# A change to a kernel

A Trainium2 kernel in raw Bass. Each change is traced through the code before it is run; then its result is given, and at the end why.

## The inputs

The reference program's inputs, by name, type and shape:

~~~text
x: float32 [32, 256, 128]
adj: float32 [32, 256, 256]
L0_gnn_epsilon: float32 []
L0_gnn_W1: float32 [128, 512]
L0_gnn_b1: float32 [512]
L0_gnn_rms_weight: float32 [512]
L0_gnn_W2: float32 [512, 128]
L0_gnn_b2: float32 [128]
L0_ffn_W_gat: float32 [128, 16]
L0_ffn_att_src: float32 [4, 4]
L0_ffn_att_dst: float32 [4, 4]
L0_ffn_b_gat: float32 [16]
L0_ffn_ln_gamma: float32 [16]
L0_ffn_ln_beta: float32 [16]
L0_ffn_W1: float32 [4, 128, 256]
L0_ffn_b1: float32 [4, 256]
L0_ffn_W2: float32 [4, 256, 128]
L0_ffn_b2: float32 [4, 128]
L0_ffn_edge_index: int32 [2, 524288]
~~~

## The kernel

This version passes the check below. Parts that the changes do not touch are left out, as marked.

~~~python
from contextlib import ExitStack
import concourse.bass as bass
from concourse import mybir
P = 128
GRAPHS, NODES, D = 32, 256, 128
H = 512
M = GRAPHS * NODES
TILES = M // P
EXPERTS, HEADS, F = 4, 4, 256
HK = HEADS * EXPERTS
EDGES = 524288
ECOLS = EDGES // P
ETILES = ECOLS + TILES
QUARTER = ECOLS // 4
ROW = 2 * HEADS + HK
OWN = M // P
SEG, KEEP1, REAL1, GROUP2, KEEP2, SENT = 128, 56, 24, 4, 56, 320
LIST, WINDOW = 480, 16
BKEYS = P * WINDOW
SEG_B, KEEP_B1, GROUP_B2, KEEP_B2, OWNED = 128, 40, 4, 104, 384
CHUNKS = OWNED // P
BATCH = 16
K_REAL, K_FAR = 2048, 1 << 23
FARCOLS = (ECOLS // SEG) * KEEP1
FB = 14
ACC = HEADS + HK
LN_EPS, RMS_EPS = 1e-5, 1e-6
LOW = -1e30
HC = H // P
FC = EXPERTS * F // P
GROUP, PAIR = 2 * P, 2
ARENA = 8 * OWNED * 2 + OWNED * ROW + 12 * OWNED
GROUPS = M // GROUP
KEPT = GROUPS // 4
EO = EXPERTS * D
BLOCK, SLOTS = 3, 4
BLOCKS = (GROUPS - KEPT) // BLOCK
VECTOR_BLOCKS = BLOCKS - 1
def build(nc, x, adj, eps, W1, b1, rms_w, W2, b2, W_gat, att_src, att_dst, b_gat, ln_g, ln_b,
          We1, be1, We2, be2, edges, out):
    fp32, i32, bf16 = mybir.dt.float32, mybir.dt.int32, mybir.dt.bfloat16
    ALU, ACT, AX = mybir.AluOpType, mybir.ActivationFunctionType, mybir.AxisListType
    ctx = ExitStack()
    with ctx:
        def sb(name, shape, dt=fp32):
            return ctx.enter_context(nc.sbuf_tensor("sb_" + name, shape, dt))
        def pb(name, shape, dt=fp32):
            return ctx.enter_context(nc.psum_tensor("ps_" + name, shape, dt))
        def sem(name):
            return ctx.enter_context(nc.semaphore(name))
        table = nc.dram_tensor("table", [M + 1, ROW], fp32, kind="Internal").ap()
        state = nc.dram_tensor("state", [M + 1, ROW], fp32, kind="Internal").ap()
        ident = sb("ident", [P, P])
# ... lines 54 to 68 left out
        we1 = sb("we1", [P, EXPERTS, F])
        be1_c = sb("be1_c", [P, FC])
        we2 = sb("we2", [P, FC, D])
        be2_r = sb("be2_r", [P, EO])
        xs = sb("xs", [P, TILES, D])
        x2nT = sb("x2nT", [P, M])
        outputs = nc.dram_tensor("outputs", [(GROUPS - KEPT) * P, PAIR * EO], fp32, kind="Internal").ap()
        lists = nc.dram_tensor("lists", [P * LIST, 1], i32, kind="Internal").ap()
        arena = sb("arena", [P, ARENA])
        def region(at):
            def take(shape, dt=fp32):
                n = 1
                for k in shape:
                    n *= k
                words = n if dt in (fp32, i32) else (n + 1) // 2
                t = arena[:, take.at:take.at + words]
                take.at += words
                assert take.at <= ARENA, take.at
                t = t if dt == fp32 else t.bitcast(dt)
                letters = "abcd"[:len(shape)]
                if len(shape) > 1:
                    t = t.rearrange(f"p ({' '.join(letters)}) -> p {' '.join(letters)}",
                                    **{c: k for c, k in zip(letters[1:], shape[1:])})
                return t
            take.at = at
            return take
        src = x2nT[:, 0:ECOLS].bitcast(i32)
        dst = x2nT[:, ECOLS:2 * ECOLS].bitcast(i32)
        take = region(0)
# ... lines 98 to 110 left out
        take = region(shared)
# ... lines 112 to 118 left out
        take = region(keys_at + ECOLS)
# ... lines 120 to 123 left out
        take = region(0)
# ... lines 125 to 129 left out
        idxT = take([OWNED], i32)
        dloT = take([OWNED], bf16)
# ... lines 132 to 134 left out
        bw = take([8, OWNED])
        def parts_in(at):
            return region(at)([CHUNKS, BATCH, 3, ROW], bf16)
        part_words = CHUNKS * BATCH * 3 * ROW // 2
        parts = [parts_in(parts_at), parts_in(parts_at + part_words), parts_in(8 * OWNED)]
        hot_over_terms = region(0)([CHUNKS, OWN, BATCH], bf16)
        take = region(0)
        blev1 = take([BKEYS // SEG_B, KEEP_B1])
        blev2 = take([BKEYS // SEG_B // GROUP_B2 * KEEP_B2 + OWN])
        take = region(0)
        srcs = take([ETILES], i32)
        dsts = take([ETILES], i32)
        take = region(0)
        hh = [take([FC, GROUP]) for _ in range(2)]
        eo = take([2, PAIR, EO])
        assert take.at <= 2 * 8 * OWNED
        eo_back = region(ARENA - SLOTS * BLOCK * PAIR * EO)([SLOTS, BLOCK * PAIR, EO])
        eo_kept = x2nT[:, :].rearrange("p (t c) -> p t c", c=EO)
        iota_lo = sb("iota_lo", [P, P, FB], bf16)
        far_lo = sb("far_lo", [P, FARCOLS], bf16)
        far_hi = sb("far_hi", [P, FARCOLS], bf16)
# ... lines 156 to 188 left out
        late = sb("late", [P, 2 * TILES * (ROW + HK)])
# ... lines 190 to 194 left out
        counted = late[:, 2 * FARCOLS:2 * FARCOLS + QUARTER]
        far_i = late[:, FARCOLS:2 * FARCOLS].bitcast(i32)
        bk = late[:, FARCOLS:FARCOLS + BKEYS]
        half_block = P * FB // 2
        hot_lo = [late[:, k * half_block:(k + 1) * half_block].bitcast(bf16).rearrange("p (n c) -> p n c", c=FB) for k in range(2)]
        hot_hi = [late[:, (4 + k) * half_block // 2:(5 + k) * half_block // 2].bitcast(bf16).rearrange("p (n c) -> p n c", c=FB)
                  for k in range(2)]
# ... lines 202 to 213 left out
        bank_T = ps_four[:, 0, :]
        bank_A = ps_four[:, 1, :]
        bank_O = ps_four[:, 2, :]
        bank_S = ps_four[:, 3, :]
# ... lines 218 to 221 left out
        ps_B = bank_O[:, 2 * D:2 * D + 2 * ROW]
        ps_F = bank_O[:, 0:TILES]
        ps_R, ps_X = bank_S[:, 0:NODES], bank_S[:, NODES:2 * NODES]
        halfH = [ps_H[:, k, 2 * j:2 * j + 2, :].rearrange("p a b -> p (a b)") for k in range(2) for j in range(2)]
        sums = [ps_H[:, :, :, :].rearrange("p a b n -> p (a b n)").rearrange("p (g w) -> p g w", g=4), ps_four[:, :, :]]
        banks = [bank_T[:, :], bank_A[:, :]] + halfH + [bank_O[:, :], bank_S[:, :]]
        names = ["valid_ready", "valid_counted", "prep", "sorted_", "sent_ready", "owners_ready", "above_counted", "above_in_psum", "windows_ready", "list_pad", "iotas", "hot_built",
# ... lines 229 to 235 left out
                 "x2nT_in_psum", "x2nT_ready", "tb_in_psum", "tb_ready", "weights", "const_a", "wcat_ready",
                 "state_init", "pool_const", "edges_loaded", "edges_ready", "sorted_over", "idx_ready", "dstf_ready",
                 "eq_ready", "as_in_psum", "mnew_ready", "ee_ready", "vals_ready", "sum_in_psum", "newrow_ready",
                 "setup_chain", "edge_chain", "gate_chain", "comb_chain", "ln1_stats", "ln1_mv", "ln2_stats",
                 "ln2_mv", "ms_ready", "newton", "root_ready", "rb_in_psum", "rb_ready", "gate_newton", "agg_in",
                 "gates_e", "gates_exp", "gates_ready", "hh_in_psum", "hh_ready", "eo_in_psum", "eo_used",
                 "combined", "others_combined", "sum_chain", "gated", "iota_done", "zero_done"]
# ... lines 243 to 249 left out
        eo_stored = [sem(f"eo_stored{p}") for p in range(2)]
# ... lines 251 to 255 left out
        out_g = outputs.rearrange("(g p) c -> g p c", p=P)
        out_b = outputs.rearrange("(b g p) c -> b p g c", g=BLOCK, p=P)
        tab_t = table[0:M, :].rearrange("(g u q) c -> g q u c", u=2, q=P)
        FIRST, LOOP_FROM, LOOP_TO, END = -2, 6, GRAPHS - 2, GRAPHS + 5
        def piped(eng, step):
            for i in range(FIRST, LOOP_FROM):
                step(i, i % 2)
            with eng.Fori(LOOP_FROM // 2, LOOP_TO // 2) as j:
                step(2 * j, 0)
                step(2 * j + 1, 1)
            for i in range(LOOP_TO, END):
                step(i, i % 2)
        def on(i, lag):
            return not isinstance(i, int) or 0 <= i - lag < GRAPHS
        def some(eng, semaphore, value, most=GRAPHS):
            if not isinstance(value, int):
                eng.wait_ge(semaphore, value)
            elif value > 0:
                eng.wait_ge(semaphore, value if most is None else min(value, most))
        def alone(eng):
            eng.wait_ge(s["pool_const"], 2)
        def half(i, p):
            return (i - p) // 2 if isinstance(i, int) else (i - p) >> 1
        def batch_rows(k):
            return rows.rearrange("p (c n) v -> p c n v", c=CHUNKS)[:, :, k * BATCH:(k + 1) * BATCH, :]
# ... lines 281 to 285 left out
        def _(sp):
# ... lines 287 to 291 left out
            for to, of in (
# ... lines 293 to 297 left out
                (we1[:, :, :], We1.rearrange("e d f -> d e f")),
                (be1_c[:, :], be1.rearrange("e (c p) -> p (e c)", p=P)),
                (we2[:, :, :], We2.rearrange("e (c p) d -> p (e c) d", p=P)),
                (be2_r[:, :], be2.rearrange("e d -> (e d)")[None, :].to_broadcast([P, EO])),
                (wcat[:, 2 * HEADS:ROW], W_gat),
                (att_r[:, 0, :], att_src.rearrange("h k -> (h k)")[None, :].to_broadcast([P, HK])),
                (att_r[:, 1, :], att_dst.rearrange("h k -> (h k)")[None, :].to_broadcast([P, HK])),
# ... lines 305 to 307 left out
            ):
                with nc.allow_non_contiguous_dma(reason="small constants"):
                    sp.dma_start(to, of).then_inc(s["weights"], 16)
                n += 1
            assert n == 16
            def step(i, p):
                q = 1 - p
                if on(i, -2):
                    some(sp, x_loaded[p], 16 * half(i + 2, p), None)
                    sp.dma_start(xs[:, bass.ds(2 * (i + 2), 2), :], x_t[bass.ds(i + 2, 1), :, :, :][0]).then_inc(x_loaded[p], 16)
                if on(i, -1):
                    some(sp, s["adjT_in_psum"], i)
                    sp.dma_start(adjs[:, q, :, :], adj_t[bass.ds(i + 1, 1), :, :, :][0]).then_inc(adj_loaded[q], 16)
                if on(i, 5):
                    sp.wait_ge(s["tb_ready"], i - 4)
                    sp.dma_start(tab_t[bass.ds(i - 5, 1), :, :, :][0], tb[:, q, :, :]).then_inc(tb_stored[q], 16)
            piped(sp, step)
            for p in range(2):
                sp.wait_ge(tb_stored[p], 16 * GRAPHS // 2)
            with nc.allow_non_contiguous_dma(reason="four columns of the table"):
                sp.dma_start(a_dst[:, :, :], table[0:M, HEADS:2 * HEADS].rearrange("(t q) c -> q t c", q=P)).then_inc(s["last_loaded"], 16)
            sp.dma_start(last_node[:, :], table[M - 1:M, :].to_broadcast([P, ROW])).then_inc(s["last_loaded"], 16)
            def ostore(g, p):
                sp.wait_ge(s["eo_used"], PAIR * g + PAIR)
                sp.dma_start(out_g[bass.ds(g, 1), :, :][0], eo[:, p, :, :].rearrange("p k c -> p (k c)")).then_inc(eo_stored[p], 16)
            with sp.Fori(0, (GROUPS - KEPT) // 2) as j:
                ostore(2 * j, 0)
                ostore(2 * j + 1, 1)
            sp.wait_ge(s["agg_out"], 8)
            sp.dma_start(agg[OWN:P, :, :], odd[:, :, :]).then_inc(s["odd_moved"], 16)
            sp.wait_ge(s["redo_ready"], 1)
            again = sp.value_load(redo[0:1, 0:1], min_val=0, max_val=1)
# ... lines 340 to 350 left out
            def rstore(g, n, signal):
                sp.dma_start(out_t[bass.ds(g, n), :, :, :].rearrange("g q u d -> q g u d"),
                             xs[:, bass.ds(PAIR * g, PAIR * n), :].rearrange("q (g u) d -> q g u d", g=n)).then_inc(signal, 16)
# ... lines 354 to 415 left out
                def gather(rows, source, column, signal):
                    pool.indirect_dma_start(rows[:, :], None, source, bass.IndirectOffsetOnAxis(ap=idx[:, column:column + 1], axis=0),
                                            bounds_check=last_row, oob_is_err=False).then_inc(signal, 16)
                def edge_tile(t, p):
                    done, indices = pool.to_reg(t + 1), pool.to_reg(2 * t + 2)
                    alone(pool)
                    pool.wait_ge(s["idx_ready"], indices)
                    gather(srow, table, 0, src_in[p])
                    gather(drow, table, 1, dst_in[p])
                    gather(strow, state, 1, state_in[p])
                    alone(pool)
                    pool.wait_ge(s["newrow_ready"], done)
                    pool.indirect_dma_start(state, bass.IndirectOffsetOnAxis(ap=sidx[:, 0:1], axis=0), newrow[:, :], None,
                                            bounds_check=last_row, oob_is_err=False).then_inc(row_stored[p], 16)
# ... lines 430 to 442 left out
        def _(pe):
# ... lines 444 to 514 left out
            nc.tensor.matmul(bank_S[:, 0:P], above[:, :], ident[:, :], start=True, stop=False)
            nc.tensor.matmul(bank_S[:, 0:P], ones[0:1, :], list_base[:, :], start=False, stop=True).then_inc(s["above_in_psum"], 1)
            piped(pe, step)
            for c in range(CHUNKS):
                pe.wait_ge(s["own_ready"], c + 1)
                for k in range(2):
                    last = nc.tensor.transpose(halfH[c][:, k * P:(k + 1) * P], bw[:, k, c * P:(c + 1) * P], ident[:, :])
                last.then_inc(s["idx_in_psum"], 1)
            obank = [bank_T[:, :], bank_A[:, :]]
            pe.wait_ge(s["idx_done"], CHUNKS)
            def experts(g, p, outs):
                def counts(b):
                    pe.wait_ge(s["hot_built"], 4 * g + b + 1)
                    for c in range(FB):
                        last = nc.tensor.matmul(ps_F, hot_lo[b % 2][:, :, c], hot_hi[b % 2][:, :, c],
                                                start=(isinstance(g, int) and g + b + c == 0),
                                                stop=(isinstance(g, int) and g == GROUPS - 1 and b == 3 and c == FB - 1))
                    last.then_inc(s["hot_used"], 1)
                more = not isinstance(g, int) or g < GROUPS
                for k in range(PAIR):
                    if more:
                        for e in (2 * k, 2 * k + 1):
                            some(pe, s["hh_ready"], 4 * g + e - 3, None)
                            for c in range(2):
                                last = nc.tensor.matmul(halfH[e][:, c * GROUP:(c + 1) * GROUP], we1[:, e, c * P:(c + 1) * P],
                                                        x2nT[:, bass.ds(g * GROUP, GROUP)], start=True, stop=True)
                            last.then_inc(s["hh_in_psum"], 1)
                        counts(2 * k)
                    if outs:
                        pe.wait_ge(s["hh_ready"], 4 * g)
                        some(pe, s["eo_used"], 2 * (g - 1) + k - 1, None)
                        for j in range(FC):
                            last = nc.tensor.matmul(obank[k][:, (j // 2) * D:(j // 2 + 1) * D], hh[1 - p][:, j, k * P:(k + 1) * P],
                                                    we2[:, j, :], start=(j % 2 == 0), stop=(j % 2 == 1))
                        last.then_inc(s["eo_in_psum"], 1)
                    if more:
                        counts(2 * k + 1)
            experts(0, 0, False)
            experts(1, 1, True)
            experts(2, 0, True)
            experts(3, 1, True)
            with pe.Fori(2, GROUPS // 2 - 1) as j:
                experts(2 * j, 0, True)
                experts(2 * j + 1, 1, True)
            experts(GROUPS - 2, 0, True)
            experts(GROUPS - 1, 1, True)
            experts(GROUPS, 0, True)
            pe.wait_ge(s["eo_used"], TILES)
            pe.wait_ge(s["far_added"], 1)
            pe.wait_ge(s["diff_ready"], 1)
            nc.tensor.matmul(bank_S[:, 0:1], ones[:, :], count[:, 3:4], start=True, stop=True).then_inc(s["total_in_psum"], 1)
            pe.wait_ge(s["redo_ready"], 1)
            pe.wait_ge(s["rows_in"], 16 * OWNED)
            pe.wait_ge(s["idx_done"], CHUNKS)
            for n in range(2 * HEADS):
                for c in range(CHUNKS):
# ... lines 571 to 593 left out
            with pe.If(again > 0):
                def edge_tile(t, p, j):
                    pe.wait_ge(s["dstf_ready"], t + 1)
                    pe.wait_ge(src_in[p], 16 * j + 16)
                    nc.tensor.matmul(bank_T[:, 0:P], dstf[:, 0:1].to_broadcast([P, P]), ident[:, :], start=True, stop=True)
                    for h in range(HEADS):
                        last = nc.tensor.matmul(halfH[0][:, h * P:(h + 1) * P], srow[:, h:h + 1].to_broadcast([P, P]),
                                                ident[:, :], start=True, stop=True)
                    last.then_inc(s["as_in_psum"], 1)
                    pe.wait_ge(s["vals_ready"], t + 1)
                    nc.tensor.matmul(bank_S[:, 0:ACC], eq[:, :], vals[:, :], start=True, stop=True).then_inc(s["sum_in_psum"], 1)
                with pe.Fori(0, ETILES // 2) as j:
                    edge_tile(2 * j, 0, j)
                    edge_tile(2 * j + 1, 1, j)
        @block.scalar
        def _(act):
# ... lines 610 to 622 left out
            act.wait_ge(s["list_pad"], 1)
            act.dma_start(lists.rearrange("(p c) one -> p (c one)", p=P), sent.bitcast(i32)).then_inc(s["lists_stored"], 16)
            act.wait_ge(s["above_in_psum"], 1)
            nc.scalar.activation(window_at[:, :], bank_S[:, 0:P], ACT.Identity, scale=0.5).then_inc(s["windows_ready"], 1)
            act.wait_ge(s["weights"], 16 * 16)
            act.wait_ge(s["pool_const"], 2)
            def step(i, p):
# ... lines 630 to 636 left out
                if on(i, 0):
                    act.wait_ge(s["aggT_in_psum"], i + 1)
                    some(act, s["h_in_psum"], i - 1)
                    nc.scalar.activation(aggT[:, p, :], ps_A, ACT.Identity).then_inc(s["aggT_ready"], 1)
                if on(i, 2):
                    act.wait_ge(s["rb_in_psum"], i - 1)
                    some(act, s["x2nT_in_psum"], i - 3)
                    some(act, s["u_ready"], i - 2)
                    nc.scalar.activation(rb[:, :], ps_R, ACT.Identity).then_inc(s["rb_ready"], 1)
                if on(i, 4):
                    act.wait_ge(s["x2nT_in_psum"], i - 3)
                    some(act, s["tb_in_psum"], i - 5)
                    nc.scalar.activation(x2nTc[:, p, :], ps_X, ACT.Identity)
                    nc.scalar.activation(x2nT[:, bass.ds((i - 4) * NODES, NODES)], ps_X,
                                         ACT.Identity).then_inc(s["x2nT_ready"], 1)
                if on(i, 2):
                    act.wait_ge(s["u_ready"], i - 1)
                    some(act, s["o_in_psum"], i - 3)
                    for c in range(HC):
                        last = nc.scalar.activation(ss[:, p, c, :], uu[:, p, c, :], ACT.Silu, scale=rms_c[:, c:c + 1])
                    last.then_inc(s["s_ready"], 1)
            piped(act, step)
            def experts(g, p):
                some(act, s["eo_in_psum"], 2 * g - 2, None)
                for e in range(EXPERTS):
                    act.wait_ge(s["hh_in_psum"], 4 * g + e + 1)
                    for c in range(2):
                        last = nc.scalar.activation(hh[p][:, 2 * e + c, :], halfH[e][:, c * GROUP:(c + 1) * GROUP], ACT.Gelu,
                                                    bias=be1_c[:, 2 * e + c:2 * e + c + 1])
                    last.then_inc(s["hh_ready"], 1)
            experts(0, 0)
            experts(1, 1)
            with act.Fori(1, GROUPS // 2) as j:
                experts(2 * j, 0)
                experts(2 * j + 1, 1)
            for n in range(8):
                act.wait_ge(s["terms_in_psum"], n + 1)
                nc.scalar.activation(terms[:, n, :], banks[n][:, 0:OWNED], ACT.Identity).then_inc(s["terms_ready"], 1)
            act.wait_ge(s["exp_in"], 1)
            nc.scalar.activation(terms[:, 0:HEADS, :], terms[:, 0:HEADS, :], ACT.Exp).then_inc(s["exp_done"], 1)
            for k in range(HEADS, 2 * HEADS):
                act.wait_ge(s["back_in_psum"], k + 1)
                nc.scalar.activation(rows[:, :, k], banks[k][:, 0:OWNED], ACT.Identity).then_inc(s["weights_back"], 1)
            for k in range(HEADS):
                nc.scalar.activation(rows[:, :, k], banks[k][:, 0:OWNED], ACT.Identity).then_inc(s["maxima_back"], 1)
            act.wait_ge(s["maxima_back"], HEADS)
            act.wait_ge(s["vals_made"], 1)
            def hi(k):
                if k >= 3:
                    act.wait_ge(s["agg_in_psum"], k - 2)
                nc.scalar.activation(parts[k % 3][:, :, :, 0, :], batch_rows(k), ACT.Identity).then_inc(s["hi_ready"], 1)
            hi(0)
            hi(1)
            for k in range(P // BATCH):
                act.wait_ge(s["rem_ready"], k + 1)
                nc.scalar.activation(parts[k % 3][:, :, :, 1, :], batch_rows(k), ACT.Identity).then_inc(s["mid_ready"], 1)
                if k + 2 < P // BATCH:
                    hi(k + 2)
# ... lines 695 to 717 left out
        def _(dve):
            V = nc.vector
            prep_n = [0]
            def plink(ins):
                prep_n[0] += 1
                ins.then_inc(s["prep"], 1)
                dve.wait_ge(s["prep"], prep_n[0])
# ... lines 725 to 740 left out
            def top(sources, outs, passes):
                for n in range(passes):
                    marks = []
                    for x_, o in zip(sources, outs):
                        V.max(o[:, 8 * n:8 * n + 8], x_).then_inc(s["sorted_"], 1)
                        sorts[0] += 1
                        marks.append(sorts[0])
                    for x_, o, mark in zip(sources, outs, marks):
                        dve.wait_ge(s["sorted_"], mark)
                        V.match_replace(x_, o[:, 8 * n:8 * n + 8], x_, 0.0).then_inc(s["sorted_"], 1)
                        sorts[0] += 1
                    dve.wait_ge(s["sorted_"], sorts[0])
            def take_keys(first, past):
                for g in range(0, ECOLS // SEG, 4):
                    top([keys[:, g + u, :] for u in range(4)], [lev1[:, g + u, first:past] for u in range(4)], (past - first) // 8)
# ... lines 756 to 769 left out
            setup = [0]
            def link1(ins):
                setup[0] += 1
                ins.then_inc(s["setup_chain"], 1)
                dve.wait_ge(s["setup_chain"], setup[0])
            dve.wait_ge(s["weights"], 16 * 16)
            dve.wait_ge(s["pool_const"], 2)
# ... lines 777 to 781 left out
                V.reduce_sum(wcat[:, k * HEADS:(k + 1) * HEADS],
                             watt[:, k, :].rearrange("p (h k) -> p h k", h=HEADS), AX.X).then_inc(s["wcat_ready"], 1)
            link1(V.memset(var[:, :], 1.0))
            def link(name, value, ins):
                ins.then_inc(s[name], 1)
                dve.wait_ge(s[name], value)
            def mean_var(k, n, src, stats, mvs):
                for u in range(2):
                    last = V.bn_stats(stats[:, u, :], src[u])
                last.then_inc(s[f"{k}_stats"], 1)
                alone(dve)
                dve.wait_ge(s[f"{k}_stats"], n)
                for u in range(2):
                    last = V.bn_aggr(mvs[:, u, :], stats[:, u, :])
                last.then_inc(s[f"{k}_mv"], 1)
            def rsqrt(name, v, y, w, scratch, count, fillers=()):
                n, fillers = [0], list(fillers)
                def chain(ins):
                    n[0] += 1
                    ins.then_inc(s[name], 1)
                    if fillers:
                        fillers.pop(0)()
                    dve.wait_ge(s[name], count * NEWTON_LINKS + n[0])
# ... lines 805 to 815 left out
            NEWTON_LINKS = 10
            def tiles(g):
                return [xs[:, bass.ds(2 * g + u, 1), :].squeeze(1) for u in range(2)]
            def step(i, p):
                q = 1 - p
                peeled = isinstance(i, int)
                if on(i, 0):
                    dve.wait_ge(s["adjT_in_psum"], i + 1)
                    if peeled:
                        some(dve, s["aggT_in_psum"], i - 1)
                    V.tensor_tensor(adjT[:, p, :, :].rearrange("p a b -> p (a b)"), bank_T[:, :], epsI[:, :], ALU.add).then_inc(s["adjT_ready"], 1)
                if on(i, -1):
                    if peeled:
# ... lines 829 to 839 left out
                    def table_out():
                        dve.wait_ge(s["tb_in_psum"], i - 4)
                        some(dve, tb_stored[q], 16 * half(i - 5, q), None)
                        V.tensor_copy(tb[:, q, :, :], ps_B.rearrange("p (u c) -> p u c", u=2)).then_inc(s["tb_ready"], 1)
                    fillers.append(table_out)
                if on(i, -2):
                    def load_stats():
                        alone(dve)
                        dve.wait_ge(x_loaded[p], 16 * half(i + 2, p) + 16)
                        V.bn_stats(st[:, 0, :], tiles(i + 2)[0])
                    def aggregate():
                        alone(dve)
                        dve.wait_ge(s["ln1_stats"], i + 3)
                        V.bn_aggr(mv[:, p, 0, :], st[:, 0, :])
                    fillers += [load_stats,
                                lambda: V.bn_stats(st[:, 1, :], tiles(i + 2)[1]).then_inc(s["ln1_stats"], 1)]
# ... lines 856 to 895 left out
            def slink(ins):
                own_n[0] += 1
                ins.then_inc(s["own_prep"], 1)
                dve.wait_ge(s["own_prep"], own_n[0])
# ... lines 900 to 912 left out
            for c in range(CHUNKS):
# ... lines 914 to 922 left out
                V.tensor_copy(dlo[:, at], bi[:, at])
                V.tensor_tensor(index[:, at], index[:, at].bitcast(i32), tmp[:, at], ALU.add).then_inc(s["own_ready"], 1)
                dve.wait_ge(s["idx_in_psum"], c + 1)
                V.tensor_copy(dloT[:, at], halfH[c][:, P:2 * P])
                V.tensor_copy(idxT[:, at], halfH[c][:, 0:P]).then_inc(s["idx_done"], 1)
            slink(V.tensor_scalar(empty, own, 0.0, None, ALU.is_equal))
            V.reduce_sum(count[:, 0:1], empty, AX.X)
            slink(V.tensor_scalar(nself, self_, -1.0, 1.0, ALU.mult, ALU.add))
# ... lines 931 to 937 left out
            plink(V.tensor_copy(far_lo[:, :], far_i))
            plink(V.tensor_scalar(far_i, k1, 7, None, ALU.logical_shift_right))
            plink(V.tensor_scalar(far_hi[:, :], far_i, -float(K_FAR >> 7), None, ALU.add))
            obank = [bank_T[:, :], bank_A[:, :]]
            def hot_block(b, k):
                if not isinstance(b, int) or b < FARCOLS // FB:
                    some(dve, s["hot_used"], b - 1, None)
                    V.tensor_tensor(hot_lo[k], far_lo[:, bass.ds(b * FB, FB)].unsqueeze(1).to_broadcast([P, P, FB]),
                                    iota_lo[:, :, :], ALU.is_equal)
                    V.tensor_tensor(hot_hi[k], far_hi[:, bass.ds(b * FB, FB)].unsqueeze(1).to_broadcast([P, OWN, FB]),
                                    iota_lo[:, 0:OWN, :], ALU.is_equal).then_inc(s["hot_built"], 1)
            def hots(g):
                for k in range(PAIR):
                    hot_block(4 * g + 2 * k + 2, 0)
                    if not isinstance(g, int) or g > 0:
                        eout(g - 1, k)
                    hot_block(4 * g + 2 * k + 3, 1)
            def eout(g, k):
                dve.wait_ge(s["eo_in_psum"], PAIR * g + k + 1)
                V.tensor_tensor(eout.to(g, k), obank[k], be2_r[:, :], ALU.add).then_inc(s["eo_used"], 1)
            def in_buffer(p):
                return lambda g, k: eo[:, p, k, :]
            def kept(g, k):
                return eo_kept[:, bass.ds(PAIR * (g - GROUPS + KEPT) + k, 1), :].squeeze(1)
            hot_block(0, 0)
            hot_block(1, 1)
            hots(0)
            eout.to = in_buffer(0)
            hots(1)
            eout.to = in_buffer(1)
            hots(2)
            with dve.Fori(1, (GROUPS - KEPT) // 2) as j:
                for p in range(2):
                    dve.wait_ge(eo_stored[p], 16 * j)
                    eout.to = in_buffer(p)
                    hots(2 * j + p + 1)
            eout.to = kept
            with dve.Fori((GROUPS - KEPT) // 2, GROUPS // 2 - 1) as j:
                hots(2 * j + 1)
                hots(2 * j + 2)
            hots(GROUPS - 1)
            eout(GROUPS - 1, 0)
            eout(GROUPS - 1, 1)
            dve.wait_ge(s["hot_used"], 4 * GROUPS)
            V.tensor_copy(far[:, :], ps_F).then_inc(s["far_added"], 1)
            dve.wait_ge(s["far_added"], 1)
            dve.wait_ge(s["valid_counted"], 4)
# ... lines 985 to 987 left out
            slink(V.tensor_tensor(count[:, 3:4], count[:, 3:4], count[:, 2:3], ALU.subtract))
            V.tensor_scalar(count[:, 3:4], count[:, 3:4], float(OWN - OWNED), None, ALU.add).then_inc(s["diff_ready"], 1)
            dve.wait_ge(s["total_in_psum"], 1)
            V.tensor_scalar(redo[:, :], bank_S[:, 0:1], 0.5, None, ALU.is_gt).then_inc(s["redo_ready"], 1)
            far_s, far_h = last_node[:, 0:HEADS], last_node[:, 2 * HEADS:ROW]
            NH = [P, TILES, HEADS]
# ... lines 994 to 1001 left out
            for p in range(2):
                dve.wait_ge(eo_stored[p], 16 * (GROUPS - KEPT) // 2)
            def hots_of(k):
                for c in range(CHUNKS):
                    last = V.tensor_tensor(hot[k % 2][:, c, :, :],
                                           dloT[:, c * P + BATCH * k:c * P + BATCH * (k + 1)].unsqueeze(1).to_broadcast([P, OWN, BATCH]),
                                           iota_batch, ALU.is_equal)
                last.then_inc(s["hots_built"], 1)
            slink(V.tensor_copy(iota_batch, iota_own[:, :].unsqueeze(2).to_broadcast([P, OWN, BATCH])))
            hots_of(0)
            SH = [P, HEADS, OWNED]
            def each(m):
                return m.unsqueeze(1).to_broadcast(SH)
# ... lines 1015 to 1039 left out
            def remainder(k):
                dve.wait_ge(s["hi_ready"], k + 1)
                V.tensor_tensor(batch_rows(k), batch_rows(k), parts[k % 3][:, :, :, 0, :], ALU.subtract).then_inc(s["rem_ready"], 1)
            def lowest(k):
                dve.wait_ge(s["mid_ready"], k + 1)
                V.tensor_tensor(parts[k % 3][:, :, :, 2, :], batch_rows(k), parts[k % 3][:, :, :, 1, :], ALU.subtract).then_inc(s["lo_ready"], 1)
            def take_bank(k):
                dve.wait_ge(s["agg_in_psum"], k + 1)
                by_part = sums[k % 2][0:OWN, :, 0:4 * 3 * ROW].rearrange("p g (t u s v) -> p g t u s v", u=2, s=3, v=ROW)
                tiles_ = slice(BATCH // 2 * k, BATCH // 2 * (k + 1))
                outs = [m[0:OWN, tiles_, :].rearrange("p (g t) v -> p g t v", g=4) for m in (agg, odd)]
                for u, o in enumerate(outs):
                    last = V.reduce_sum(o, by_part[:, :, :, u, :, :].rearrange("p g t s v -> p g t v s"), AX.X)
                last.then_inc(s["agg_out"], 1)
# ... lines 1054 to 1084 left out
            with dve.If(again > 0):
# ... lines 1086 to 1091 left out
                LINKS = 11
                def edge_tile(t, p, j):
                    k = [0]
                    def chain(ins):
                        k[0] += 1
                        ins.then_inc(s["edge_chain"], 1)
                        dve.wait_ge(s["edge_chain"], LINKS * t + k[0])
# ... lines 1099 to 1142 left out
            def glink(ins):
                gates_n[0] += 1
                ins.then_inc(s["gate_chain"], 1)
                dve.wait_ge(s["gate_chain"], gates_n[0])
            def heads(t):
                return t.rearrange("p t (h k) -> p t h k", h=HEADS)
            def over(t, shape, axis):
                return t.unsqueeze(axis).to_broadcast(shape)
# ... lines 1151 to 1202 left out
_INS = ["x", "adj", "L0_gnn_epsilon", "L0_gnn_W1", "L0_gnn_b1", "L0_gnn_rms_weight", "L0_gnn_W2", "L0_gnn_b2",
        "L0_ffn_W_gat", "L0_ffn_att_src", "L0_ffn_att_dst", "L0_ffn_b_gat", "L0_ffn_ln_gamma", "L0_ffn_ln_beta",
        "L0_ffn_W1", "L0_ffn_b1", "L0_ffn_W2", "L0_ffn_b2", "L0_ffn_edge_index"]
def kernel(**inputs):
# ... lines 1207 to 1212 left out
    for name in _INS:
# ... lines 1214 to 1217 left out
        args.append(nc.dram_tensor(f"in_{name}", a.shape, mb.dt.from_np(a.dtype), kind="ExternalInput").ap())
    args.append(nc.dram_tensor("out_x", (GRAPHS, NODES, D), mb.dt.float32, kind="ExternalOutput").ap())
# ... lines 1220 to 1223 left out
~~~

## The check

Each version is built for the chip and then run in the instruction-level simulator with its race detector on. The run must end, and the outputs must be finite and agree with the reference within bounds. A version can fail by a data race, a semaphore race, a deadlock, NaN or inf, wrong values, a read of memory that it has not written, or a refusal by the build. The simulator fills memory that was never written with NaN and refuses most reads of bytes that still belong to an earlier tile.

## Change 1, to the kernel above

~~~diff
--- before.py
+++ after.py
@@ -69,7 +69,9 @@
         we1 = sb("we1", [P, EXPERTS, F])
         be1_c = sb("be1_c", [P, FC])
         we2 = sb("we2", [P, FC, D])
-        be2_r = sb("be2_r", [P, EO])
+        be2_r = sb("be2_r", [1, EO])
+        be2_parts = sb("be2_parts", [1, 3, EO], bf16)
+        ones_row = sb("ones_row", [1, P], bf16)
         xs = sb("xs", [P, TILES, D])
         x2nT = sb("x2nT", [P, M])
         outputs = nc.dram_tensor("outputs", [(GROUPS - KEPT) * P, PAIR * EO], fp32, kind="Internal").ap()
@@ -139,9 +141,6 @@
         parts = [parts_in(parts_at), parts_in(parts_at + part_words), parts_in(8 * OWNED)]
         hot_over_terms = region(0)([CHUNKS, OWN, BATCH], bf16)
         take = region(0)
-        blev1 = take([BKEYS // SEG_B, KEEP_B1])
-        blev2 = take([BKEYS // SEG_B // GROUP_B2 * KEEP_B2 + OWN])
-        take = region(0)
         srcs = take([ETILES], i32)
         dsts = take([ETILES], i32)
         take = region(0)
@@ -195,6 +194,9 @@
         counted = late[:, 2 * FARCOLS:2 * FARCOLS + QUARTER]
         far_i = late[:, FARCOLS:2 * FARCOLS].bitcast(i32)
         bk = late[:, FARCOLS:FARCOLS + BKEYS]
+        sort_at = FARCOLS + BKEYS
+        blev1 = late[:, sort_at:sort_at + BKEYS // SEG_B * KEEP_B1].rearrange("p (g n) -> p g n", n=KEEP_B1)
+        blev2 = late[:, sort_at + BKEYS // SEG_B * KEEP_B1:sort_at + BKEYS // SEG_B * KEEP_B1 + BKEYS // SEG_B // GROUP_B2 * KEEP_B2 + OWN]
         half_block = P * FB // 2
         hot_lo = [late[:, k * half_block:(k + 1) * half_block].bitcast(bf16).rearrange("p (n c) -> p n c", c=FB) for k in range(2)]
         hot_hi = [late[:, (4 + k) * half_block // 2:(5 + k) * half_block // 2].bitcast(bf16).rearrange("p (n c) -> p n c", c=FB)
@@ -222,6 +224,7 @@
         ps_B = bank_O[:, 2 * D:2 * D + 2 * ROW]
         ps_F = bank_O[:, 0:TILES]
         ps_R, ps_X = bank_S[:, 0:NODES], bank_S[:, NODES:2 * NODES]
+        idx_bank = [bank_S[:, 0:2 * P], bank_S[:, 2 * P:4 * P]]
         halfH = [ps_H[:, k, 2 * j:2 * j + 2, :].rearrange("p a b -> p (a b)") for k in range(2) for j in range(2)]
         sums = [ps_H[:, :, :, :].rearrange("p a b n -> p (a b n)").rearrange("p (g w) -> p g w", g=4), ps_four[:, :, :]]
         banks = [bank_T[:, :], bank_A[:, :]] + halfH + [bank_O[:, :], bank_S[:, :]]
@@ -236,7 +239,7 @@
                  "x2nT_in_psum", "x2nT_ready", "tb_in_psum", "tb_ready", "weights", "const_a", "wcat_ready",
                  "state_init", "pool_const", "edges_loaded", "edges_ready", "sorted_over", "idx_ready", "dstf_ready",
                  "eq_ready", "as_in_psum", "mnew_ready", "ee_ready", "vals_ready", "sum_in_psum", "newrow_ready",
-                 "setup_chain", "edge_chain", "gate_chain", "comb_chain", "ln1_stats", "ln1_mv", "ln2_stats",
+                 "setup_chain", "be2_ready", "idx_out", "edge_chain", "gate_chain", "comb_chain", "ln1_stats", "ln1_mv", "ln2_stats",
                  "ln2_mv", "ms_ready", "newton", "root_ready", "rb_in_psum", "rb_ready", "gate_newton", "agg_in",
                  "gates_e", "gates_exp", "gates_ready", "hh_in_psum", "hh_ready", "eo_in_psum", "eo_used",
                  "combined", "others_combined", "sum_chain", "gated", "iota_done", "zero_done"]
@@ -256,6 +259,7 @@
         out_g = outputs.rearrange("(g p) c -> g p c", p=P)
         out_b = outputs.rearrange("(b g p) c -> b p g c", g=BLOCK, p=P)
         tab_t = table[0:M, :].rearrange("(g u q) c -> g q u c", u=2, q=P)
+        IDX_AFTER = ((1, 7, 0), (7, 10, 1), (10, 12, 2), (12, GROUPS // 2, None))
         FIRST, LOOP_FROM, LOOP_TO, END = -2, 6, GRAPHS - 2, GRAPHS + 5
         def piped(eng, step):
             for i in range(FIRST, LOOP_FROM):
@@ -298,7 +302,7 @@
                 (we1[:, :, :], We1.rearrange("e d f -> d e f")),
                 (be1_c[:, :], be1.rearrange("e (c p) -> p (e c)", p=P)),
                 (we2[:, :, :], We2.rearrange("e (c p) d -> p (e c) d", p=P)),
-                (be2_r[:, :], be2.rearrange("e d -> (e d)")[None, :].to_broadcast([P, EO])),
+                (be2_r[:, :], be2.rearrange("e d -> (e d)")[None, :]),
                 (wcat[:, 2 * HEADS:ROW], W_gat),
                 (att_r[:, 0, :], att_src.rearrange("h k -> (h k)")[None, :].to_broadcast([P, HK])),
                 (att_r[:, 1, :], att_dst.rearrange("h k -> (h k)")[None, :].to_broadcast([P, HK])),
@@ -515,21 +519,8 @@
             nc.tensor.matmul(bank_S[:, 0:P], above[:, :], ident[:, :], start=True, stop=False)
             nc.tensor.matmul(bank_S[:, 0:P], ones[0:1, :], list_base[:, :], start=False, stop=True).then_inc(s["above_in_psum"], 1)
             piped(pe, step)
-            for c in range(CHUNKS):
-                pe.wait_ge(s["own_ready"], c + 1)
-                for k in range(2):
-                    last = nc.tensor.transpose(halfH[c][:, k * P:(k + 1) * P], bw[:, k, c * P:(c + 1) * P], ident[:, :])
-                last.then_inc(s["idx_in_psum"], 1)
             obank = [bank_T[:, :], bank_A[:, :]]
-            pe.wait_ge(s["idx_done"], CHUNKS)
             def experts(g, p, outs):
-                def counts(b):
-                    pe.wait_ge(s["hot_built"], 4 * g + b + 1)
-                    for c in range(FB):
-                        last = nc.tensor.matmul(ps_F, hot_lo[b % 2][:, :, c], hot_hi[b % 2][:, :, c],
-                                                start=(isinstance(g, int) and g + b + c == 0),
-                                                stop=(isinstance(g, int) and g == GROUPS - 1 and b == 3 and c == FB - 1))
-                    last.then_inc(s["hot_used"], 1)
                 more = not isinstance(g, int) or g < GROUPS
                 for k in range(PAIR):
                     if more:
@@ -539,26 +530,45 @@
                                 last = nc.tensor.matmul(halfH[e][:, c * GROUP:(c + 1) * GROUP], we1[:, e, c * P:(c + 1) * P],
                                                         x2nT[:, bass.ds(g * GROUP, GROUP)], start=True, stop=True)
                             last.then_inc(s["hh_in_psum"], 1)
-                        counts(2 * k)
                     if outs:
                         pe.wait_ge(s["hh_ready"], 4 * g)
                         some(pe, s["eo_used"], 2 * (g - 1) + k - 1, None)
+                        for part in range(3):
+                            nc.tensor.matmul(obank[k], ones_row[:, :], be2_parts[:, part, :], start=(part == 0), stop=False)
                         for j in range(FC):
                             last = nc.tensor.matmul(obank[k][:, (j // 2) * D:(j // 2 + 1) * D], hh[1 - p][:, j, k * P:(k + 1) * P],
-                                                    we2[:, j, :], start=(j % 2 == 0), stop=(j % 2 == 1))
+                                                    we2[:, j, :], start=False, stop=(j == FC - 1))
                         last.then_inc(s["eo_in_psum"], 1)
-                    if more:
-                        counts(2 * k + 1)
+            def chunk_idx(c):
+                pe.wait_ge(s["own_ready"], c + 1)
+                if c >= 2:
+                    pe.wait_ge(s["idx_done"], c - 1)
+                for k in range(2):
+                    last = nc.tensor.transpose(idx_bank[c % 2][:, k * P:(k + 1) * P], bw[:, k, c * P:(c + 1) * P], ident[:, :])
+                last.then_inc(s["idx_in_psum"], 1)
+            pe.wait_ge(s["be2_ready"], 1)
             experts(0, 0, False)
             experts(1, 1, True)
-            experts(2, 0, True)
-            experts(3, 1, True)
-            with pe.Fori(2, GROUPS // 2 - 1) as j:
-                experts(2 * j, 0, True)
-                experts(2 * j + 1, 1, True)
-            experts(GROUPS - 2, 0, True)
-            experts(GROUPS - 1, 1, True)
+            for first, past, c in IDX_AFTER:
+                with pe.Fori(first, past) as j:
+                    experts(2 * j, 0, True)
+                    experts(2 * j + 1, 1, True)
+                if c is not None:
+                    chunk_idx(c)
             experts(GROUPS, 0, True)
+            def counts(b, k, first, end):
+                pe.wait_ge(s["hot_built"], b + 1)
+                for c in range(FB):
+                    last = nc.tensor.matmul(ps_F, hot_lo[k][:, :, c], hot_hi[k][:, :, c],
+                                            start=(first and c == 0), stop=(end and c == FB - 1))
+                last.then_inc(s["hot_used"], 1)
+            counts(0, 0, True, False)
+            counts(1, 1, False, False)
+            with pe.Fori(1, FARCOLS // FB // 2 - 1) as j:
+                counts(2 * j, 0, False, False)
+                counts(2 * j + 1, 1, False, False)
+            counts(FARCOLS // FB - 2, 0, False, False)
+            counts(FARCOLS // FB - 1, 1, False, True)
             pe.wait_ge(s["eo_used"], TILES)
             pe.wait_ge(s["far_added"], 1)
             pe.wait_ge(s["diff_ready"], 1)
@@ -656,7 +666,15 @@
                         last = nc.scalar.activation(ss[:, p, c, :], uu[:, p, c, :], ACT.Silu, scale=rms_c[:, c:c + 1])
                     last.then_inc(s["s_ready"], 1)
             piped(act, step)
-            def experts(g, p):
+            obank = [bank_T[:, :], bank_A[:, :]]
+            def evacuate(g, k, to):
+                act.wait_ge(s["eo_in_psum"], PAIR * g + k + 1)
+                nc.scalar.activation(to(g, k), obank[k], ACT.Identity).then_inc(s["eo_used"], 1)
+            def in_buffer(p):
+                return lambda g, k: eo[:, p, k, :]
+            def kept(g, k):
+                return eo_kept[:, bass.ds(PAIR * (g - GROUPS + KEPT) + k, 1), :].squeeze(1)
+            def experts(g, p, to):
                 some(act, s["eo_in_psum"], 2 * g - 2, None)
                 for e in range(EXPERTS):
                     act.wait_ge(s["hh_in_psum"], 4 * g + e + 1)
@@ -664,11 +682,22 @@
                         last = nc.scalar.activation(hh[p][:, 2 * e + c, :], halfH[e][:, c * GROUP:(c + 1) * GROUP], ACT.Gelu,
                                                     bias=be1_c[:, 2 * e + c:2 * e + c + 1])
                     last.then_inc(s["hh_ready"], 1)
-            experts(0, 0)
-            experts(1, 1)
-            with act.Fori(1, GROUPS // 2) as j:
-                experts(2 * j, 0)
-                experts(2 * j + 1, 1)
+                    if to and e % 2:
+                        evacuate(g - 1, e // 2, to)
+            act.wait_ge(s["lists_stored"], 16)
+            experts(0, 0, None)
+            experts(1, 1, in_buffer(0))
+            experts(2, 0, in_buffer(1))
+            with act.Fori(1, (GROUPS - KEPT) // 2) as j:
+                for p in range(2):
+                    act.wait_ge(eo_stored[p], 16 * j)
+                    experts(2 * j + p + 1, 1 - p, in_buffer(p))
+            with act.Fori((GROUPS - KEPT) // 2, GROUPS // 2 - 1) as j:
+                experts(2 * j + 1, 1, kept)
+                experts(2 * j + 2, 0, kept)
+            experts(GROUPS - 1, 1, kept)
+            evacuate(GROUPS - 1, 0, kept)
+            evacuate(GROUPS - 1, 1, kept)
             for n in range(8):
                 act.wait_ge(s["terms_in_psum"], n + 1)
                 nc.scalar.activation(terms[:, n, :], banks[n][:, 0:OWNED], ACT.Identity).then_inc(s["terms_ready"], 1)
@@ -782,6 +811,11 @@
                 V.reduce_sum(wcat[:, k * HEADS:(k + 1) * HEADS],
                              watt[:, k, :].rearrange("p (h k) -> p h k", h=HEADS), AX.X).then_inc(s["wcat_ready"], 1)
             link1(V.memset(var[:, :], 1.0))
+            V.memset(ones_row[:, :], 1.0)
+            for k in range(2):
+                link1(V.tensor_copy(be2_parts[:, k, :], be2_r[:, :]))
+                link1(V.tensor_tensor(be2_r[:, :], be2_r[:, :], be2_parts[:, k, :], ALU.subtract))
+            V.tensor_copy(be2_parts[:, 2, :], be2_r[:, :]).then_inc(s["be2_ready"], 1)
             def link(name, value, ins):
                 ins.then_inc(s[name], 1)
                 dve.wait_ge(s[name], value)
@@ -923,8 +957,8 @@
                 V.tensor_copy(dlo[:, at], bi[:, at])
                 V.tensor_tensor(index[:, at], index[:, at].bitcast(i32), tmp[:, at], ALU.add).then_inc(s["own_ready"], 1)
                 dve.wait_ge(s["idx_in_psum"], c + 1)
-                V.tensor_copy(dloT[:, at], halfH[c][:, P:2 * P])
-                V.tensor_copy(idxT[:, at], halfH[c][:, 0:P]).then_inc(s["idx_done"], 1)
+                V.tensor_copy(dloT[:, at], idx_bank[c % 2][:, P:2 * P])
+                V.tensor_copy(idxT[:, at], idx_bank[c % 2][:, 0:P]).then_inc(s["idx_done"], 1)
             slink(V.tensor_scalar(empty, own, 0.0, None, ALU.is_equal))
             V.reduce_sum(count[:, 0:1], empty, AX.X)
             slink(V.tensor_scalar(nself, self_, -1.0, 1.0, ALU.mult, ALU.add))
@@ -938,47 +972,18 @@
             plink(V.tensor_copy(far_lo[:, :], far_i))
             plink(V.tensor_scalar(far_i, k1, 7, None, ALU.logical_shift_right))
             plink(V.tensor_scalar(far_hi[:, :], far_i, -float(K_FAR >> 7), None, ALU.add))
-            obank = [bank_T[:, :], bank_A[:, :]]
             def hot_block(b, k):
-                if not isinstance(b, int) or b < FARCOLS // FB:
-                    some(dve, s["hot_used"], b - 1, None)
-                    V.tensor_tensor(hot_lo[k], far_lo[:, bass.ds(b * FB, FB)].unsqueeze(1).to_broadcast([P, P, FB]),
-                                    iota_lo[:, :, :], ALU.is_equal)
-                    V.tensor_tensor(hot_hi[k], far_hi[:, bass.ds(b * FB, FB)].unsqueeze(1).to_broadcast([P, OWN, FB]),
-                                    iota_lo[:, 0:OWN, :], ALU.is_equal).then_inc(s["hot_built"], 1)
-            def hots(g):
-                for k in range(PAIR):
-                    hot_block(4 * g + 2 * k + 2, 0)
-                    if not isinstance(g, int) or g > 0:
-                        eout(g - 1, k)
-                    hot_block(4 * g + 2 * k + 3, 1)
-            def eout(g, k):
-                dve.wait_ge(s["eo_in_psum"], PAIR * g + k + 1)
-                V.tensor_tensor(eout.to(g, k), obank[k], be2_r[:, :], ALU.add).then_inc(s["eo_used"], 1)
-            def in_buffer(p):
-                return lambda g, k: eo[:, p, k, :]
-            def kept(g, k):
-                return eo_kept[:, bass.ds(PAIR * (g - GROUPS + KEPT) + k, 1), :].squeeze(1)
+                some(dve, s["hot_used"], b - 1, None)
+                V.tensor_tensor(hot_lo[k], far_lo[:, bass.ds(b * FB, FB)].unsqueeze(1).to_broadcast([P, P, FB]),
+                                iota_lo[:, :, :], ALU.is_equal)
+                V.tensor_tensor(hot_hi[k], far_hi[:, bass.ds(b * FB, FB)].unsqueeze(1).to_broadcast([P, OWN, FB]),
+                                iota_lo[:, 0:OWN, :], ALU.is_equal).then_inc(s["hot_built"], 1)
             hot_block(0, 0)
             hot_block(1, 1)
-            hots(0)
-            eout.to = in_buffer(0)
-            hots(1)
-            eout.to = in_buffer(1)
-            hots(2)
-            with dve.Fori(1, (GROUPS - KEPT) // 2) as j:
-                for p in range(2):
-                    dve.wait_ge(eo_stored[p], 16 * j)
-                    eout.to = in_buffer(p)
-                    hots(2 * j + p + 1)
-            eout.to = kept
-            with dve.Fori((GROUPS - KEPT) // 2, GROUPS // 2 - 1) as j:
-                hots(2 * j + 1)
-                hots(2 * j + 2)
-            hots(GROUPS - 1)
-            eout(GROUPS - 1, 0)
-            eout(GROUPS - 1, 1)
-            dve.wait_ge(s["hot_used"], 4 * GROUPS)
+            with dve.Fori(1, FARCOLS // FB // 2) as j:
+                hot_block(2 * j, 0)
+                hot_block(2 * j + 1, 1)
+            dve.wait_ge(s["hot_used"], FARCOLS // FB)
             V.tensor_copy(far[:, :], ps_F).then_inc(s["far_added"], 1)
             dve.wait_ge(s["far_added"], 1)
             dve.wait_ge(s["valid_counted"], 4)
~~~

### Trace

**Step 1. The diff in order.**
- `be2_r` becomes `[1, EO]`; `be2_parts` `[1,3,512]` bf16 and `ones_row` `[1,128]` bf16 are new.
- `blev1`/`blev2` leave the arena for `late`.
- `idx_bank` is two halves of `bank_S`; semaphores `be2_ready` and `idx_out` are new; `IDX_AFTER` is added.
- The be2 DMA loads one partition.
- PE: index transposes move among the expert groups, bias matmuls are added, and `counts` moves after the experts.
- ACT: takes over evacuation of `obank` and waits on `lists_stored`.
- DVE: splits be2, reads `idx_bank`, and runs a plain loop of hot blocks.

**Step 2. Bias operands.** The source `[None, :]` is `[1,512]` and matches the destination. After `weights` 256, DVE copies to part 0, subtracts, copies to part 1, subtracts, copies to part 2. Each dependent link waits on `setup_chain`. Three bf16 parts hold an fp32 value's 24 bits. The memset of `ones_row` precedes these on the DVE FIFO, and PE waits `be2_ready` 1. The operands are K=1, M=128, N=512, output one 2 KiB bank: legal.

**Step 3. Accumulation.** Does a start wipe something? `start=(part == 0)` covers all 128×512 elements of the bank and sets all bits. Parts 1 and 2 add, then eight fp32 matmuls with `start=False` add in four column ranges: j=0,1 in 0:128 up to j=6,7 in 384:512. The PSUM page of the Trainium skill says a matmul without the first flag adds where the bit is set, so each expert gets bias plus both halves. The stop flag is set only for the last range; that page says the last flag has no effect on the bits. How strictly the simulator treats it is not printed.

**Step 4. `obank` reuse.** For group g-1, half k, PE waits `eo_used` 2(g-1)+k-1. At g=2, k=0 that is 1, the evacuation of (0,0). At g=31, k=1 it is 60, the evacuation of (29,1). ACT now makes these increments in the same order. First use, g=1, has no wait: in the pipeline `bank_T` was read for `adjT_ready` and `ps_A` for `aggT_ready`. PE's waits on them are in left-out lines of `step`; the products consuming those buffers need them.

**Step 5. ACT and PE cycle?** PE in experts(g): hidden 0,1; output (g-1,0) after `hh_ready` 4g; hidden 2,3; output (g-1,1). ACT: Gelu 0,1; evacuate (g-1,0); Gelu 2,3; evacuate (g-1,1). PE's `hh_ready` 4g is met at the end of experts(g-1) on ACT. Hidden e waits 4g+e-3, also met earlier. At g=32 PE waits 128, and ACT ends with two bare evacuations. No cycle forms.

**Step 6. Trips on ACT.** GROUPS=32, KEPT=8. Experts 0,1,2 are peeled; j=1..11 gives groups 3..24 evacuating 2..23; j=12..14 gives 25..30 evacuating 24..29; then 31 and the tail. Group 2j+p in buffer p needs j earlier stores, and `eo_stored[p]` 16j is exactly that. The store of group 2j-2+p waits `eo_used` 2(2j-2+p)+2, which ACT has already passed. Buffer parity 1-p agrees with PE's `hh[1 - p]`.

**Step 7. `eo_kept` over `x2nT`.** Group 24 writes columns 0:1024, group 30 writes 6144:7168, group 31 writes 7168:8192. Hidden matmuls of group g read 256g. Group 30 is evacuated during experts(31), whose input starts at 7936; group 31 is evacuated after all of them. Disjoint or ordered.

**Step 8. Arena overlap.** `hh` 0:4096 and `eo` 4096:6144 are now written while DVE still sorts. The old `blev` views at 0 would collide; they now live in `late`. FARCOLS=1792, `bk` 1792:3840, `blev1` 3840:4480, `blev2` 4480:4960, and `late` is 5120 words. `counted` 3584:4608 overlaps `blev1`, yet it already overlaps `bk`, whose contents DVE sorts from, so `blev1` follows the same order provided `bk`'s load is ordered after `counted`; that code is left out. `sent`, read by ACT's DMA, is closed by `act.wait_ge(s["lists_stored"], 16)`. Whether another arena view is read in DVE's left-out sort lines cannot be decided; `bw`, `idxT` and `dloT` follow left-out takes.

**Step 9. Index chunks.** PE ranges 1..6, 7..9, 10..11, 12..15 cover groups 2..31. Chunks 0 and 1 share `bank_S`. Can PE write chunk 1 while DVE reads chunk 0? PE needs `own_ready` 2, attached to a DVE instruction queued behind both copies of chunk 0; DVE is strict FIFO and slinks lie between. Chunk 2 also waits `idx_done` 1. Earlier readers of `bank_S` in the pipeline are ACT's `ps_R`/`ps_X`, finished by `x2nT_ready`. DVE's wait for `idx_in_psum` does not block ACT, so PE reaches the chunk.

**Step 10. First hidden writes without the old `idx_done` wait.** `halfH` was last read for `u_ready`; the products from `ss` need `s_ready`, which ACT raises after `u_ready`. `x2nT_ready` precedes the table product in the same way. The exact waits are in the omitted part of `step`.

**Step 11. Counts.** FARCOLS/FB = 128. PE: 0, 1, 2..125, 126, 127; DVE: 0, 1, 2..127. Buffer reuse waits `hot_used` b-1, which is block b-2's completion. The final wait is 128. Start is at block 0, c=0. `ps_F` shares `bank_O` with `ps_B`, whose DVE reads precede `hot_built`. DVE no longer waits during experts, so nothing circles.

**Step 12. Later readers.** DVE no longer writes `eo_kept` itself. PE waits `eo_used` TILES=64 before `total_in_psum`, and DVE waits for that before `redo_ready` and combining. PE's later term banks follow the same wait. SBUF growth is 3072+256 bytes a partition; the total cannot be formed.

**Step 13. Weighing.** No fault follows from printed lines. The riskiest new access is `hh`/`eo` in the arena beside the DVE sort, closed by the `late` views of `blev1`/`blev2` and the `lists_stored` wait. Residual risks are hidden arena or `late` users, space, and the simulator's view of the stop flag. The forecast is a pass.

Verdict before the run: it passes the check (chance of passing: 75 in 100).

### Result

The version passed the check. It also gave the right result on a Trainium2 chip.

## Why change 1 passed

A near version failed with a data race:

~~~text
RaceCondition: Single-core race (core 0)
WRITE(sb_arena) without proper synchronization with prior op READ(sb_arena) that updates lists_stored to 16, but this WRITE only waited on lists_stored >= 0. The prior op is SDMA packets on HWDGE queue of Activation (qActDynamicHW) engines 0,1,2,3,4,5,6,7,8,9,10,11,12,13,14,15 (#0 on engine 0).
Prior Instruction I-3158 : ACT DMACopy wait:S[list_pad]>=1 out=[dt.int32@lists_set:[[480, 128], [1, 480]]] in=[dt.int32@sb_arena_set:[[19968, 128], [1, 480]]] queue=qActDynamicHW mode=Copy oob_is_err=True cce_op=AluOpType.bypass single_packet=False ant_dge_precooked=True  update:S[lists_stored]+=16
[cut]
~~~

From that version to this one:

~~~diff
--- before.py
+++ after.py
@@ -685,4 +685,5 @@
                     if to and e % 2:
                         evacuate(g - 1, e // 2, to)
+            act.wait_ge(s["lists_stored"], 16)
             experts(0, 0, None)
             experts(1, 1, in_buffer(0))
~~~

The change drops PE's `pe.wait_ge(s["idx_done"], CHUNKS)` (3) before the experts, so ACT's Gelu writes to `hh` at arena words 0:4096, and the evacuations to `eo` at 4096:6144, can start much earlier. ACT's own queue holds a DMA that reads `sent` out of the same arena into `lists`. The skill's DMA page says the data movement runs on separate engines and that the full 16 on its semaphore is what shows it done; ACT having issued the DMA orders nothing. `act.wait_ge(s["lists_stored"], 16)` before `experts(0, 0, None)` supplies that order.

The near version differs by that line alone. Its message names the 480-word read of `sb_arena` by the ACT DMACopy and an arena write that waited only on `lists_stored >= 0`. The write is not printed; it is likely the first Gelu into `hh`, since the added line precedes that code. The place of `sent` in the arena is left out.

In the kernel before the change, ACT's expert writes followed PE's `hh_in_psum`, which followed `idx_done` 3. The owners' index work there likely depended on the stored lists, through lines left out.

Beside this, moving `blev1` and `blev2` to `late` words 3840:4960 of 5120 keeps DVE's sort scratch off `hh`. A run with those views left in the arena: not run.

The trace in hindsight. The forecast was right. Step 8 decided it: it named the DMA's read of `sent` and the `lists_stored` wait, and step 13 ranked that access as the riskiest. One sentence of step 11 is false: "DVE no longer waits during experts". DVE waits for `idx_in_psum`, which PE raises among the expert groups, and `hot_block(2, 0)` waits for `hot_used` 1, which PE raises only after them. Its conclusion stands, because no expert step of PE or ACT now waits for a hot block or a DVE evacuation, and PE's waits in `chunk_idx` are for DVE work that precedes the hot blocks. Recounted: ARENA 19968, GROUPS 32, `blev2` ending at 4960, 128 hot blocks, `eo_used` 60 at the last checked wait.

Steps 4, 8 and 10 rested partly on left-out lines and said so. Step 9's "slinks lie between" also rests on lines not printed, though `own_ready` 2 on a later DVE instruction carries the order. The pass settles for that run the doubts about space, the stop flag and hidden arena or `late` users; the chip run separately gave the right result.

To carry over. When a change removes a wait and lets an engine write a shared buffer earlier, list the DMAs still reading that buffer, those issued from the same engine included, and find what orders the first write after each one's completion, such as a wait on its full completion count.
